# A change to a kernel

A Trainium2 kernel in raw Bass. Each change is traced through the code before it is run; then its result is given, and at the end why.

## The inputs

The reference program's inputs, by name, type and shape:

~~~text
x: float32 [8, 256, 128]
ctx_1024: float32 [8, 64, 128]
mask_1x1xSxS2_fk1: float32 [1, 1, 256, 64]
mask_BxSxS2_bk1: bool [8, 256, 64]
L0_xattn_wq: float32 [128, 128]
L0_xattn_bq: float32 [128]
L0_xattn_wk: float32 [128, 128]
L0_xattn_bk: float32 [128]
L0_xattn_wv: float32 [128, 128]
L0_xattn_bv: float32 [128]
L0_xattn_wo: float32 [128, 128]
L0_xattn_bo: float32 [128]
L0_ffn_n1_w: float32 [128]
L0_ffn_n2_w: float32 [128]
L0_ffn_wq: float32 [128, 128]
L0_ffn_wk: float32 [128, 128]
L0_ffn_wv: float32 [128, 128]
L0_ffn_wo: float32 [128, 128]
L0_ffn_qn_w: float32 [8]
L0_ffn_kn_w: float32 [8]
L0_ffn_gate_w: float32 [4, 128]
L0_ffn_e0_up: float32 [256, 128]
L0_ffn_e0_down: float32 [128, 256]
L0_ffn_e1_w1: float32 [256, 128]
L0_ffn_e1_w2: float32 [256, 128]
L0_ffn_e1_down: float32 [128, 256]
L0_ffn_e2_l1: float32 [256, 128]
L0_ffn_e2_l2: float32 [256, 256]
L0_ffn_e2_l3: float32 [256, 256]
L0_ffn_e2_l4: float32 [128, 256]
L0_ffn_e3_down: float32 [128, 128]
L0_ffn_e3_up: float32 [256, 128]
L0_ffn_e3_out: float32 [128, 256]
L1_xattn_wq: float32 [16, 128, 64]
L1_xattn_bq: float32 [16, 64]
L1_xattn_wk: float32 [16, 128, 64]
L1_xattn_bk: float32 [16, 64]
L1_xattn_wv: float32 [16, 128, 64]
L1_xattn_bv: float32 [16, 64]
L1_xattn_wo: float32 [1024, 128]
L1_xattn_bo: float32 [128]
L1_ffn_gate_w: float32 [128, 8]
L1_ffn_w1: float32 [8, 128, 512]
L1_ffn_w3: float32 [8, 128, 512]
L1_ffn_w2: float32 [8, 512, 128]
L2_xattn_Wq: float32 [128, 128]
L2_xattn_bq: float32 [128]
L2_xattn_Wk: float32 [128, 128]
L2_xattn_bk: float32 [128]
L2_xattn_Wv: float32 [128, 128]
L2_xattn_bv: float32 [128]
L2_xattn_Wo: float32 [128, 128]
L2_xattn_bo: float32 [128]
L2_ffn_Wg: float32 [8, 128]
L2_ffn_W1: float32 [8, 256, 128]
L2_ffn_W2: float32 [8, 256, 128]
L2_ffn_W3: float32 [8, 128, 256]
L3_xattn_w_cq: float32 [128]
L3_xattn_b_cq: float32 []
L3_xattn_w_c: float32 [128]
L3_xattn_b_c: float32 []
L3_xattn_w_q: float32 [128]
L3_xattn_b_q: float32 []
L3_xattn_W_l: float32 [128, 512]
L3_xattn_b_l: float32 [128]
L3_ffn_gate_w: float32 [64, 128]
L3_ffn_gate_bias: float32 [64]
L3_ffn_eg_w: float32 [64, 64, 128]
L3_ffn_eu_w: float32 [64, 64, 128]
L3_ffn_ed_w: float32 [64, 128, 64]
L3_ffn_sg_w: float32 [128, 128]
L3_ffn_su_w: float32 [128, 128]
L3_ffn_sd_w: float32 [128, 128]
~~~

## The kernel

This version passes the check below. Parts that the changes do not touch are left out, as marked.

~~~python
from contextlib import ExitStack
import concourse.bass as bass
from concourse import mybir
F32 = mybir.dt.float32
F32R = mybir.dt.float32r
BF16 = mybir.dt.bfloat16
U8 = mybir.dt.uint8
ALU = mybir.AluOpType
ACT = mybir.ActivationFunctionType
X = mybir.AxisListType.X
P = 128
B, S, D = 8, 256, 128
KEYS = 64
TILES = B * S // P
TPB = S // P
HEADS = 16
HD = D // HEADS
GROUP = 4
GROUPS = TILES // GROUP
# ... lines 20 to 22 left out
def wait(eng, sem, value):
    if not isinstance(value, int) or value > 0:
        eng.wait_ge(sem, value)
def ds(i, n):
    return bass.ds(i * n, n)
class Memory:
    def __init__(self, nc, stack, tag=""):
        self.nc, self.stack, self.tag = nc, stack, tag
    def sb(self, name, shape, dt=F32):
        return self.stack.enter_context(self.nc.sbuf_tensor(self.tag + name, shape, dt))
    def ps(self, name, cols=512):
        return self.stack.enter_context(self.nc.psum_tensor(self.tag + name, [P, cols], F32))
    def sem(self, name):
        handle = self.stack.enter_context(self.nc.semaphore(self.tag + name))
        if self.tag:
            SPENT.append(handle.num)
        return handle
SPENT = []
def clear_spent(nc):
# ... lines 42 to 47 left out
                while n < len(nums) and nums[n] == nums[0] + n:
                    n += 1
                pool.sem_clear(range(nums[0], nums[0] + n))
                nums = nums[n:]
# ... lines 52 to 58 stand in the diff
        stats = m.sb("stats", [P, TILES, 6])
        sum2, dif, ssq, mean, dif2, var, std, rstd, std2, rstd2 = (m.sb(n, [P, TILES]) for n in (
            "sum2", "dif", "ssq", "mean", "dif2", "var", "std", "rstd", "std2", "rstd2"))
        scratch = m.sb("scratch", [P, 1])
        zn = [m.sb(f"zn{i}", [P, GROUP, D]) for i in range(2)]
        ps_t = [m.ps(f"ps_t{i}") for i in range(2)]
        E = gate_w.shape[1] if gate_w is not None else 0
        ps_g = m.ps("ps_g", max(512, TILES * E)) if gate_w is not None else None
        var_ready, std_ready, rstd2_ready = m.sem("var_ready"), m.sem("std_ready"), m.sem("rstd2_ready")
        normed, turned = m.sem("normed"), m.sem("turned")
        evacuated, logits_done, high_ready = m.sem("evacuated"), m.sem("logits_done"), m.sem("high_ready")
# ... lines 70 to 73 left out
        def _(dve):
            def low_part(g):
                cols = slice(g * 512, (g + 1) * 512)
                dve.wait_ge(high_ready, g + 1)
                nc.vector.tensor_tensor(parts[1][:, cols], out_T[:, cols], parts[0][:, cols], ALU.subtract)
# ... lines 79 to 101 left out
            for g in range(GROUPS):
# ... lines 103 to 121 left out
                if parts is not None and g > 0:
                    low_part(g - 1)
            if parts is not None:
                low_part(GROUPS - 1)
            if gate_w is not None:
                dve.wait_ge(logits_done, 1)
# ... lines 128 to 133 stand in the diff
                act.wait_ge(var_ready, half + 1)
                last = nc.scalar.activation(std[:, h], var[:, h], ACT.Sqrt, scale=root[0], bias=root[1])
                if out_natural is not None:
                    last = nc.scalar.activation(std2[:, h], var[:, h], ACT.Sqrt, scale=second[0], bias=second[1])
                last.then_inc(std_ready, 1)
            for g in range(GROUPS):
# ... lines 140 to 142 left out
                if parts is not None:
                    act.wait_ge(evacuated, g + 1)
                    nc.scalar.activation(parts[0][:, g * 512:(g + 1) * 512], out_T[:, g * 512:(g + 1) * 512], ACT.Copy)\
                        .then_inc(high_ready, 1)
# ... lines 147 to 150 left out
        def _(pe):
# ... lines 152 to 168 left out
            if gate_w is not None:
                router(GROUPS - 1).then_inc(logits_done, 1)
# ... lines 171 to 181 left out
def rotate(eng, step, lags=LAGS):
# ... lines 183 to 191 left out
def project_small(nc, tag, w, zT, ctx2T, ident, qT_all, kT_all, v2_all):
    with ExitStack() as stack:
# ... lines 194 to 197 left out
        q_done, q_out, k_done, v_done = m.sem("q_done"), m.sem("q_out"), m.sem("k_done"), m.sem("v_done")
# ... lines 199 to 226 left out
def attend_small(nc, tag, x, w, qT_all, kT_all, v2_all, ident, headmask, scale, neg=None, loads=None):
    with ExitStack() as stack:
# ... lines 229 to 240 left out
        ps_t = m.ps("ps_t", 1024)
# ... lines 242 to 307 left out
        def _(act):
            act.wait_ge(zeroed, 1)
            def step(t, r, b):
                p = r % 2
                if live(t, 0) and p == 0:
                    wait(act, o_done, t - 2)
                    for half in range(2):
                        rows = slice(64 * half, 64 * half + 64)
                        out = vaug[r // 2][rows, :].rearrange("p (j c) -> p j c", c=NA + 16)
                        src = v2_all[rows, bass.ds(b, 1), :].rearrange("p a (j e d) -> p (a j) e d", e=2, d=HD)
# ... lines 318 to 404 left out
def attend_wide(nc, tag, x, w, zT, kT_all, vT_all, ident, neg, ident_b, loads=None):
    scale = 0.125
    with ExitStack() as stack:
# ... lines 408 to 418 left out
        ps_t = m.ps("ps_t", 1024)
# ... lines 420 to 559 left out
def project_self(nc, tag, w, zT, ident, q_all, k_all, v_all, eps_tile):
    HALF = TILES // 2
    with ExitStack() as stack:
# ... lines 563 to 568 left out
        ps_t = {n: [m.ps(f"ps_{n}{i}") for i in range(2)] for n in "qk"}
        (p_done, sq_ready, ms_ready, root_ready, inverse_ready, n_ready, t_done, high_ready, low_ready) = (
            m.sem(n) for n in ("p_done", "sq_ready", "ms_ready", "root_ready", "inverse_ready", "n_ready", "t_done",
                               "high_ready", "low_ready"))
# ... lines 573 to 602 left out
        def _(act):
# ... lines 604 to 613 left out
            def high(t):
                act.wait_ge(t_done, t + 1)
                for n in "qk":
                    last = nc.scalar.activation(out_of[n][:, t, :, :].rearrange("p g c -> p (g c)"),
                                                ps_t[n][t % 2][0:ROWS, :], ACT.Copy, scale=w[n + "n"][:, 0:1])
                last.then_inc(high_ready, 1)
# ... lines 620 to 643 left out
        def _(dve):
# ... lines 645 to 652 left out
            def low(t):
                dve.wait_ge(high_ready, t + 1)
                for n in "qk":
                    r = low_rows[n]
                    part = out_of[n][r, t, :, :].rearrange("p g c -> p (g c)")
# ... lines 658 to 669 left out
def attend_self(nc, tag, x2, w, q_all, k_all, v_all, ident, groupmask, causal, ident_b):
    scale = float(HD) ** -0.5
    NA = D + HEADS
    CH = 12
    with ExitStack() as stack:
# ... lines 675 to 686 left out
        ps_t = [m.ps(f"ps_t{i}") for i in range(2)]
# ... lines 688 to 703 left out
        def alive(n, lag):
            return not isinstance(n, int) or 0 <= n - lag < B * CH
# ... lines 706 to 735 left out
        def _(pool):
            def fill(b):
# ... lines 738 to 746 left out
                for kb in range(2):
                    out = vaug[kb][:, :].rearrange("p (h c) -> p h c", c=NA + HD)[:, :, 0:HD]
                    src = v_all[:, bass.ds(b * 2 + kb, 1), :].rearrange("p a (h d) -> p (a h) d", d=HD)
# ... lines 750 to 807 left out
        def _(act):
            def step(n, r, b):
# ... lines 810 to 814 left out
                if alive(n, 0):
                    act.wait_ge(sub_done, n + 1)
                    nc.scalar.activation(sm[r % 3][:, :], sm[r % 3][:, :], ACT.Exp, scale=scale).then_inc(p_ready, 1)
                if found := finishing(TURN, r, b):
# ... lines 819 to 821 left out
                    nc.scalar.activation(onT[:, :], ps_w[:, 0:P], ACT.Copy).then_inc(onT_ready, 1)
            rotate_chunks(act, step, 8)
        @block.vector
        def _(dve):
# ... lines 826 to 832 left out
            def step(n, r, b):
                if alive(n, 0):
                    heads = 4 if r < 4 else 2
                    dve.wait_ge(s_done, n + 1)
                    wait(dve, t_done, n - 2)
# ... lines 838 to 840 left out
                    nc.vector.tensor_tensor(sm[r % 3][:, :].rearrange("p (h k) -> p h k", h=heads), s3,
                                            mx[r % 2][:, 0:heads].unsqueeze(2).broadcast_to([P, heads, 512 // heads]),
                                            ALU.subtract).then_inc(sub_done, 1)
                if found := finishing(NORMALISE, r, b):
                    par, tile = found
                    dve.wait_ge(pv_done, (b if r == 7 else b - 1) * CH + (4 if par == 0 else CH))
# ... lines 847 to 853 left out
                if found := finishing(ADD, r, b):
# ... lines 855 to 857 left out
                    nc.vector.tensor_tensor(row, row, ps_w[:, P + KEEP:2 * P], ALU.add).then_inc(x_done, 1)
            rotate_chunks(dve, step, 8)
def attend_two_way(nc, tag, x, w, zT, ctxT, ctx_nat, ident, ones, many):
    with ExitStack() as stack:
# ... lines 862 to 884 left out
        (wq_ready, qrow_done, set_up, slots_ready, s_done, sub_done, exp_done, a_ready, a_turned, aT_ready,
         row_sub, row_exp, row_ready, c_done, c2q_ready, ready, o_done, x_done, bias_added) = (m.sem(n) for n in (
# ... lines 887 to 890 left out
        block.sync(many.loads)
        @block.gpsimd
        def _(pool):
            def bias(i):
                for t in range(2 * TPB):
                    row = x[:, bass.ds(i * 2 * TPB + t, 1), :].rearrange("p a b -> p (a b)")
# ... lines 897 to 909 stand in the diff
            nc.tensor.matmul(ps_q[:, :], wq_bc[:, :], ctxT[:, :], start=True, stop=True).then_inc(qrow_done, 1)
            pe.wait_ge(set_up, 1)
            with pe.Fori(0, B // 2) as i:
                for r in two:
# ... lines 914 to 931 left out
                for r in two:
                    pe.wait_ge(ready, i * 2 + r + 1)
                    for j in range(TPB):
                        cols = slice(j * P, (j + 1) * P)
                        out = ps_s[r][:, S + j * P:S + (j + 1) * P]
                        nc.tensor.matmul(out, zs[r][:, cols], w14[r][:, :], start=True, stop=False)
                        nc.tensor.matmul(out, c2q[r][:, cols], w["wl"][:, 1, :], start=False, stop=False)
                        last = nc.tensor.matmul(out, prod[r][:, cols], w["wl"][:, 2, :], start=False, stop=True)
# ... lines 940 to 946 stand in the diff
                    nc.scalar.activation(flat, flat, ACT.Exp).then_inc(exp_done, 1)
                for r in two:
                    act.wait_ge(a_turned, i * 2 + r + 1)
                    nc.scalar.activation(aT[r][:, :], ps_a[r][0:KEYS, 0:S], ACT.Copy).then_inc(aT_ready, 1)
                    act.wait_ge(row_sub, i * 2 + r + 1)
                    nc.scalar.activation(row[r][:, :], row[r][:, :], ACT.Exp).then_inc(row_exp, 1)
# ... lines 953 to 958 stand in the diff
            nc.vector.tensor_tensor(const[:, :], w["b_q"][:, 0:1], w["b_c"][:, 0:1], ALU.add).then_inc(wq_ready, 1)
            nc.vector.tensor_scalar(R[:, 0:B * KEYS], ctxT[:, :], w["w_cq"][:, 0:1], w["w_c"][:, 0:1],
                                    ALU.mult, ALU.add)
            nc.vector.memset(R[:, B * KEYS:], 0.0)
            dve.drain()
            nc.vector.tensor_tensor(const[:, :], const[:, :], w["b_cq"][:, 0:1], ALU.add)
            dve.drain()
            dve.wait_ge(qrow_done, 1)
            nc.vector.tensor_scalar(qrow[:, :], ps_q[:, :], const[:, 0:1], None, ALU.add).then_inc(set_up, 1)
            dve.drain()
            with dve.Fori(0, B // 2) as i:
# ... lines 970 to 1004 left out
                for r in two:
# ... lines 1006 to 1012 left out
                    nc.vector.tensor_tensor(prod[r][:, :], zs[r][:, :], c2q[r][:, :], ALU.mult).then_inc(ready, 1)
# ... lines 1014 to 1019 left out
def top2_gates(nc, m, dve, act_sem, dve_sem, L, e, G, E, rank, eps):
# ... lines 1021 to 1038 left out
    nc.vector.tensor_tensor(e[:, :, :], L[:, :, :], wide(mx), ALU.subtract).then_inc(dve_sem, 1)
# ... lines 1040 to 1055 left out
    nc.vector.scalar_tensor_tensor(out=s2[:, :], in0=s1[:, :], scalar=eps, in1=s2[:, :], op0=ALU.mult, op1=ALU.add)
    dve.drain()
    nc.vector.reciprocal(s2[:, :], s2[:, :])
    dve.drain()
# ... lines 1060 to 1145 stand in the diff
                        if u >= 2:
                            pe.wait_ge(h_ready, p * U + u - 1)
                        rhs = [part[:, g * 512:(g + 1) * 512] for part in z]
                        for bank, name in ((ps_a[u % 2], "w1"), (ps_b[u % 2], "w3")):
                            lhs = [part[name][e][:, f * P:(f + 1) * P] for part in (weights.high, weights.low)]
                            three_passes(nc, bank[:, :], lhs, rhs).then_inc(up_done, 1)
                        if k > 0:
                            down(k - 1, f)
                for f in range(NF):
                    down(K - 1, f)
        @block.scalar
        def _(act):
            act.wait_ge(logits_shifted, 1)
# ... lines 1159 to 1169 stand in the diff
            with dve.Fori(0, E // 2) as p:
                def add(k):
                    dve.wait_ge(down_done, p * K + k + 1)
                    for j in range(GROUP):
                        t = (k % GROUPS) * GROUP + j
                        last = nc.vector.scalar_tensor_tensor(
                            out=x[:, t, :], in0=ps_y[k % 2][:, j * D:(j + 1) * D],
# ... lines 1177 to 1192 stand in the diff
    HID = ("a0", "a1", "u0", "u1", "b0", "b1", "g0", "v0", "g1", "v1", "c0", "c1", "d0", "p0", "p1")
    ORDER = HID[:13] + ("y0", "p0", "p1", "y1", "y2", "y3")
    ACT_OPS = ("a0", "a1", "u0", "u1", "b0", "b1", "g0", "g1", "c0", "c1", "d0", "p0", "p1")
    NB = 5
# ... lines 1197 to 1200 left out
    with ExitStack() as stack:
        m = Memory(nc, stack, tag)
        h = {n: m.sb("h_" + n, [P, 512]) for n in ACT_OPS + ("m0", "m1")}
        G = m.sb("G", [P, TILES, 4])
        gate_exp = m.sb("gate_exp", [P, TILES, 4])
        ps_h = [m.ps(f"ps_h{i}") for i in range(NB)]
        ps_y = [m.ps(f"ps_y{i}") for i in range(2)]
        logits_shifted, gates_exp = m.sem("logits_shifted"), m.sem("gates_exp")
        block_done, act_done, gated_done, down_done, added = (m.sem(n) for n in (
# ... lines 1210 to 1212 left out
        def wait_for(eng, names, g):
            gated = [int(n[1]) + 1 for n in names if n[0] == "m"]
            acts = [ACT_OPS.index(n) + 1 for n in names if n[0] != "m"]
            if gated:
                eng.wait_ge(gated_done, g * 2 + max(gated))
            if acts:
                eng.wait_ge(act_done, g * len(ACT_OPS) + max(acts))
        @block.tensor
        def _(pe):
            with pe.Fori(0, GROUPS) as g:
                for name in ORDER:
                    if name in DOWN:
                        inputs, wn, e = DOWN[name]
                        pe.wait_ge(added, g * 4 + max(0, e - 1))
# ... lines 1227 to 1231 left out
                        last.then_inc(down_done, 1)
# ... lines 1233 to 1240 left out
                    cols = slice(int(name[1]) * P, int(name[1]) * P + P)
# ... lines 1242 to 1250 left out
        def _(act):
            act.wait_ge(logits_shifted, 1)
            e_flat = gate_exp[:, :, :].rearrange("p a b -> p (a b)")
            nc.scalar.activation(e_flat, e_flat, ACT.Exp).then_inc(gates_exp, 1)
            with act.Fori(0, GROUPS) as g:
                for name in ACT_OPS:
                    act.wait_ge(block_done, g * len(HID) + HID.index(name) + 1)
                    gate = name[0] == "g"
                    nc.scalar.activation(h[name][:, :], bank[name][:, :], ACT.Tanh if gate else ACT.Gelu,
                                         scale=0.5 if gate else 1.0).then_inc(act_done, 1)
        @block.vector
        def _(dve):
            top2_gates(nc, m, dve, gates_exp, logits_shifted, L, gate_exp, G, 4, rank, 1.0e-8)
            with dve.Fori(0, GROUPS) as g:
                for k in range(2):
# ... lines 1266 to 1271 left out
                    nc.vector.scalar_tensor_tensor(out=out, in0=tanh, scalar=0.5, in1=bank[f"v{k}"][:, :],
                                                   op0=ALU.mult, op1=ALU.mult).then_inc(gated_done, 1)
                for e in range(4):
                    dve.wait_ge(down_done, g * 4 + e + 1)
                    for j in range(GROUP):
                        row = x2[:, bass.ds(g * GROUP + j, 1), KEEP:D].rearrange("p a b -> p (a b)")
                        last = nc.vector.scalar_tensor_tensor(
                            out=row, in0=ps_y[e % 2][:, j * D + KEEP:(j + 1) * D],
                            scalar=G[:, bass.ds(g * GROUP + j, 1), e], in1=row, op0=ALU.mult, op1=ALU.add)
                    last.then_inc(added, 1)
                    dve.drain()
            nc.vector.tensor_tensor(x[:, :, :], x[:, :, :], x2[:, :, :], ALU.add)
# ... lines 1284 to 1311 stand in the diff
def experts_many(nc, tag, x, z, L, bias, weights, ident):
    E, W, GRP = 64, 64, 8
    ALL = E + 2
    CE = 6
    CH = ALL // CE
    NC = CE * W
    NBK = NC // P
    SENTINEL = 3.0e38
    PAIR = 2 * CH
    with ExitStack() as stack:
        m = Memory(nc, stack, tag)
# ... lines 1323 to 1329 stand in the diff
        cand = m.sb("cand", [P, TILES, ALL])
        rest = m.sb("rest", [P, TILES, ALL])
        top = m.sb("top", [P, TILES, 8])
        den = m.sb("den", [P, TILES])
        ps_a = [m.ps(f"ps_a{i}") for i in range(2)]
# ... lines 1335 to 1344 stand in the diff
                step(c, c, 0)
            with eng.Fori(1, TILES // 2) as i:
                for c in range(PAIR):
                    step(i * PAIR + c, c, i)
            for c in range(lags):
                step(TILES * CH + c, c, TILES // 2)
        def alive(n, lag):
            return not isinstance(n, int) or 0 <= n - lag < TILES * CH
        def back(c, lag):
            return (c - lag) % PAIR
        @block.tensor
        def _(pe):
            def step(n, c, i):
# ... lines 1358 to 1364 stand in the diff
                if alive(n, 0):
                    if c % CH == 0:
                        pe.wait_ge(z_ready, i * 2 + c // CH + 1)
                    wait(pe, h_ready, n - 1)
                    cols = slice(c % CH * NC, (c % CH + 1) * NC)
                    lhs = [part[:, :] for part in zs[c // CH]]
                    three_passes(nc, ps_a[c % 2][:, 0:NC], lhs, [w[:, cols] for w in weights.gate]).then_inc(a_done, 1)
# ... lines 1372 to 1384 stand in the diff
        def _(act):
            act_in = L[:, :, :].rearrange("p a b -> p (a b)")
            nc.scalar.activation(act_in, act_in, ACT.Sigmoid).then_inc(scores_ready, 1)
            def step(n, c, i):
                if alive(n, 0):
                    act.wait_ge(a_done, n + 1)
                    wait(act, h_ready, n - 1)
                    nc.scalar.activation(s[c % 2][:, :], ps_a[c % 2][:, 0:NC], ACT.Silu).then_inc(s_ready, 1)
                if alive(n, 2):
# ... lines 1394 to 1400 stand in the diff
            def tokens(tile, slot):
                for part in range(2):
                    last = nc.gpsimd.tensor_copy(zs[slot][part][:, :], z[part][:, ds(tile, P)])
                last.then_inc(z_ready, 1)
            tokens(0, 0)
            tokens(1, 1)
            pool.wait_ge(gates_ready, 1)
            def step(n, c, i):
                pool.wait_ge(h_ready, n + 1)
                h3 = h[c % 2][:, :].rearrange("p (e i) -> p e i", i=W)
                gate = G[:, bass.ds(i * 2 + c // CH, 1), c % CH * CE:(c % CH + 1) * CE].rearrange("p a b -> p (a b)")
                nc.gpsimd.tensor_tensor(h3, h3, gate.unsqueeze(2).broadcast_to([P, CE, W]), ALU.mult)\
                    .then_inc(g_ready, 1)
            for c in range(CH + 2):
                step(c, c, 0)
            with pool.Fori(1, TILES // 2) as i:
                n0 = i * PAIR - PAIR
                pool.wait_ge(b_done, n0 + CH)
# ... lines 1419 to 1421 left out
                for c in range(CH + 2):
                    if c == 2:
                        pool.wait_ge(b_done, n0 + PAIR)
# ... lines 1425 to 1429 left out
        def _(dve):
            flat = lambda a: a.rearrange("p a b -> p (a b)")
            dve.wait_ge(scores_ready, 1)
# ... lines 1433 to 1464 left out
            nc.vector.tensor_tensor(G[:, :, 0:E], rest[:, :, 0:E],
                                    den[:, :].unsqueeze(2).broadcast_to([P, TILES, E]), ALU.mult)
            nc.vector.memset(G[:, :, E:ALL], 1.0).then_inc(gates_ready, 1)
            def step(n, c, i):
                if alive(n, 0):
                    dve.wait_ge(s_ready, n + 1)
                    dve.wait_ge(b_done, n + 1)
# ... lines 1472 to 1477 stand in the diff
                    row = x[:, bass.ds(i * 2 if half == 0 else i * 2 - 1, 1), :].rearrange("p a b -> p (a b)")
                    nc.vector.tensor_tensor(row, row, ps_y[half][:, 0:D], ALU.add).then_inc(added, 1)
            rotate_chunks(dve, step, 3)
def arrive(nc, sem, value):
    with nc.Block() as block:
        @block.sync
        def _(sp):
            sp.wait_ge(sem, value)
def build(nc, A, out, stages=99):
    with ExitStack() as top:
        m = Memory(nc, top)
        x = m.sb("x", [P, TILES, D])
        zT = m.sb("zT", [P, TILES * P])
        ident = m.sb("ident", [P, P])
        headmask = m.sb("headmask", [P, HEADS])
        rank = m.sb("rank", [P, 8])
        groupmask = m.sb("groupmask", [ROWS, HG])
        ones = m.sb("ones", [1, P])
        zero = m.sb("zero", [P, 1])
        eps = m.sb("eps", [P, 3])
        logits = {E: m.sb(f"logits{E}", [P, TILES, E]) for E in (4, 8)}
# ... lines 1499 to 1510 left out
        x_loaded = [m.sem(f"x_loaded{g}") for g in range(GROUPS)]
        ident_loaded, first_loaded, soon_loaded, later_loaded = (m.sem(n) for n in (
            "ident_loaded", "first_loaded", "soon_loaded", "later_loaded"))
        stored = m.sem("stored")
        root_ln, root_rms = (1.0, eps[:, 0:1]), (1.0, eps[:, 1:2])
# ... lines 1516 to 1550 left out
        with nc.Block() as block:
            @block.sync
            def _(sp):
                for g in range(GROUPS):
# ... lines 1555 to 1557 left out
                    if g == 0:
                        sp.dma_start(ident[:, :], A["ident"]).then_inc(ident_loaded, 16)
# ... lines 1560 to 1571 left out
        idn, hm = ident[:, :], headmask[:, :]
        def finish():
            with nc.Block() as block:
                @block.sync
                def _(sp):
                    sp.dma_start(out.rearrange("(t p) d -> p t d", p=P), x[:, :, :]).then_inc(stored, 16)
                    sp.wait_ge(stored, 16)
        normalise(nc, "n0_", x, idn, root_ln, zT, arrived=x_loaded, ident_loaded=ident_loaded, then=ACT.Exp,
                  loads=load(first, first_loaded))
        with ExitStack() as stack:
            ms = Memory(nc, stack, "su_")
            ps_c = ms.ps("ps_c")
            turned, masked, copied = ms.sem("turned"), ms.sem("masked"), ms.sem("copied")
# ... lines 1585 to 1638 left out
        if stages >= 4:
            with ExitStack() as stack:
                mw = Memory(nc, stack, "w1_")
                weights = StreamedExperts(nc, mw, zero[:, 0:1], 8, 4, A["L1w1"], A["L1w3"], A["L1w2"])
# ... lines 1643 to 1645 left out
                experts_gated(nc, "e1_", x, z, logits[8], rank, weights)
        early.close()
        clear_spent(nc)
        if stages >= 5:
            normalise(nc, "n6_", x, idn, root_ln, zT, then=ACT.Exp)
            with ExitStack() as stack:
                ml = Memory(nc, stack, "a2_")
# ... lines 1653 to 1658 stand in the diff
                weights = StreamedExperts(nc, mw, zero[:, 0:1], 8, 2, A["L2w1"], A["L2w3"], A["L2w2"])
# ... lines 1660 to 1673 stand in the diff
            experts_many(nc, "e3_", x, z, logits[64], bias3[:, :], many, idn)
        finish()
def lay_out(i):
    import numpy as np
    c = lambda a: np.ascontiguousarray(a)
    rows = lambda v: c(np.broadcast_to(v.reshape(1, -1), (P, v.size)))
    col = lambda v: c(v.reshape(-1, 1))
    split = lambda a: c(a.reshape(-1, P, a.shape[-1]).transpose(1, 0, 2))
    f = {k: np.asarray(v) for k, v in i.items()}
    a = {"x": f["x"].reshape(-1, D), "ctx": f["ctx_1024"].reshape(-1, D),
# ... lines 1684 to 1688 left out
         "rank": np.tile(np.arange(8, 0, -1, dtype=np.float32), (P, 1)),
# ... lines 1690 to 1710 left out
    down = lambda w: c(w.reshape(8, -1, P, D).transpose(0, 2, 1, 3).reshape(8, P, -1))
# ... lines 1712 to 1723 left out
    down = np.concatenate([f["L3_ffn_ed_w"].transpose(0, 2, 1).reshape(-1, D), f["L3_ffn_sd_w"].T])
# ... lines 1725 to 1738 left out
~~~

## The check

Each version is built for the chip and then run in the instruction-level simulator with its race detector on. The run must end, and the outputs must be finite and agree with the reference within bounds. A version can fail by a data race, a semaphore race, a deadlock, NaN or inf, wrong values, a read of memory that it has not written, or a refusal by the build. The simulator fills memory that was never written with NaN and refuses most reads of bytes that still belong to an earlier tile. The race detector takes semaphore waits and drains, with what follows from them, as order. Queue order serves between TensorE's matmuls and transposes, except in the row-tile case below; on another engine it does not order a compute instruction's write after an earlier compute instruction's read, whatever the distance. It also counts as data races, when nothing orders them, two engines on one PSUM bank and 32-partition quadrant, reads included; two matmuls from different row tiles of one tiling mode into one bank and quadrant; and two Pool instructions in which different Q7 cores both read or both write the same 16 partitions, the cores being counted from each operand's start partition. A wait on an engine's compute instruction covers its earlier compute instructions. Most reads of SBUF or PSUM bytes last written under another tensor's name are refused, padding included.

## Change 1, to the kernel above

~~~diff
--- before.py
+++ after.py
@@ -52,7 +52,7 @@
     SPENT.clear()
 def normalise(nc, tag, src, ident, root, out_T, center=True, second=None, out_natural=None, channel_scale=1.0,
               gate_w=None, logits=None, arrived=None, ident_loaded=None, then=None, loads=None, parts=None,
-              meanwhile=None):
+              meanwhile=None, before=None):
     HALF = TILES // 2
     with ExitStack() as stack:
         m = Memory(nc, stack, tag)
@@ -128,6 +128,8 @@
                 nc.vector.tensor_copy(logits[:, :, :], ps_g[:, 0:TILES * E].rearrange("p (a b) -> p a b", b=E))
         @block.scalar
         def _(act):
+            if before is not None:
+                before(act)
             nc.scalar.activation(scratch[:, :], root[1], ACT.Sqrt)
             for half in range(2):
                 h = slice(half * HALF, (half + 1) * HALF)
@@ -897,13 +899,14 @@
                     last = nc.gpsimd.tensor_tensor(row, row, w["b_l"][:, :], ALU.add)
                 last.then_inc(bias_added, 1)
             with pool.Fori(0, B // 2) as i:
+                pool.wait_ge(many.high_made, i + 1)
                 pool.wait_ge(x_done, i * 2)
                 for r in two:
                     nc.gpsimd.tensor_copy(zs[r][:, :], zT[:, ds(i * 2 + r, S)])
                     nc.gpsimd.tensor_copy(cn[r][:, :], ctx_nat[:, bass.ds(i * 2 + r, 1), :]
                                           .rearrange("p a b -> p (a b)")).then_inc(slots_ready, 1)
                 bias(i)
-                many.split(pool, i)
+                many.make_low(pool, i)
         @block.tensor
         def _(pe):
             pe.wait_ge(wq_ready, 1)
@@ -940,7 +943,7 @@
                     last.then_inc(o_done, 1)
         @block.scalar
         def _(act):
-            with act.Fori(0, B // 2) as i:
+            def pair(i):
                 for r in two:
                     act.wait_ge(sub_done, i * 2 + r + 1)
                     flat = a[r][:, :, :].rearrange("p a b -> p (a b)")
@@ -953,6 +956,10 @@
                 for r in two:
                     act.wait_ge(c_done, i * 2 + r + 1)
                     nc.scalar.activation(c2q[r][:, :], ps_c[r][:, 0:S], ACT.Copy).then_inc(c2q_ready, 1)
+            with act.Fori(0, B // 2 - 1) as i:
+                pair(i)
+                many.make_high(act, i + 1)
+            pair(B // 2 - 1)
         @block.vector
         def _(dve):
             nc.vector.tensor_copy(wq_bc[:, :], w["w_q"][:, 0:1].broadcast_to([P, P]))
@@ -1060,86 +1067,113 @@
     nc.vector.tensor_tensor(G[:, :, :], sel[:, :, :], wide(s2), ALU.mult)
     dve.drain()
 class StreamedExperts:
+    NAMES = ("w1", "w3", "w2")
     def __init__(self, nc, m, zero, E, NF, w1, w3, w2):
-        self.zero = zero
-        self.nc, self.E, self.NF, self.src = nc, E, NF, (w1, w3, w2)
-        self.raw = {n: [m.sb(f"{n}_{i}", [P, NF * P]) for i in range(2)] for n in ("w1", "w3", "w2")}
-        self.high = {n: [m.sb(f"{n}h_{i}", [P, NF * P], F32R) for i in range(2)] for n in ("w1", "w3")}
-        self.low = {n: [m.sb(f"{n}l_{i}", [P, NF * P], F32R) for i in range(2)] for n in ("w1", "w3")}
+        self.nc, self.zero, self.E, self.NF, self.src = nc, zero, E, NF, (w1, w3, w2)
+        slots = lambda n, dt: [m.sb(f"{n}_{i}", [P, NF * P], dt) for i in range(2)]
+        self.raw = {n: slots(n, F32) for n in self.NAMES}
+        self.high = {n: slots(n + "h", F32R) for n in self.NAMES}
+        self.low = {n: slots(n + "l", F32R) for n in self.NAMES}
         self.loaded = [m.sem(f"w_loaded{i}") for i in range(2)]
         self.low_made = m.sem("low_made")
     def load(self, sp, p, e):
-        for name, src in zip(("w1", "w3", "w2"), self.src):
+        for name, src in zip(self.NAMES, self.src):
             sp.dma_start(self.raw[name][e][:, :], src[bass.ds(p * 2 + e, 1)].rearrange("a p n -> p (a n)"))\
                 .then_inc(self.loaded[e], 16)
-    def split(self, pool, p, e):
-        pool.wait_ge(self.loaded[e], p * 48 + 48)
-        for name in ("w1", "w3"):
-            self.nc.gpsimd.tensor_tensor(self.high[name][e][:, :], self.raw[name][e][:, :],
-                                         self.zero.broadcast_to([P, self.NF * P]), ALU.add)
-        pool.drain()
-        for name in ("w1", "w3"):
-            last = self.nc.gpsimd.tensor_tensor(self.low[name][e][:, :], self.raw[name][e][:, :],
-                                                self.high[name][e][:, :], ALU.subtract)
-        last.then_inc(self.low_made, 1)
+    def split_step(self, pool, e, i):
+        name = self.NAMES[i % 3]
+        raw, high, low = (w[name][e][:, :] for w in (self.raw, self.high, self.low))
+        if i < 3:
+            self.nc.gpsimd.tensor_tensor(high, raw, self.zero.broadcast_to([P, self.NF * P]), ALU.add)
+            return
+        if i == 3:
+            pool.drain()
+        last = self.nc.gpsimd.tensor_tensor(low, raw, high, ALU.subtract)
+        if i == 5:
+            last.then_inc(self.low_made, 1)
     def first_loads(self, sp):
         for e in range(2):
             self.load(sp, 0, e)
     def first_splits(self, pool):
         for e in range(2):
-            self.split(pool, 0, e)
+            pool.wait_ge(self.loaded[e], 48)
+            for i in range(6):
+                self.split_step(pool, e, i)
 def three_passes(nc, out, lhs, rhs, start=True, stop=True):
-    nc.tensor.matmul(out, lhs[1], rhs[0], start=start, stop=False)
-    nc.tensor.matmul(out, lhs[0], rhs[1], start=False, stop=False)
-    return nc.tensor.matmul(out, lhs[0], rhs[0], start=False, stop=stop)
-def experts_gated(nc, tag, x, z, L, rank, weights):
+    nc.tensor.matmul(out, lhs[1], rhs[0], start=start, stop=False, skip_group_check=True)
+    nc.tensor.matmul(out, lhs[0], rhs[1], start=False, stop=False, skip_group_check=True)
+    return nc.tensor.matmul(out, lhs[0], rhs[0], start=False, stop=stop, skip_group_check=True)
+def experts_gated(nc, tag, x, z, L, rank, weights, then_load=None):
     E, NF = weights.E, weights.NF
     U = 2 * GROUPS * NF
     K = 2 * GROUPS
+    RING = 4
     with ExitStack() as stack:
         m = Memory(nc, stack, tag)
         s = [m.sb(f"s{i}", [P, 512]) for i in range(2)]
-        h = [m.sb(f"h{i}", [P, NF, 512]) for i in range(2)]
+        h = [m.sb(f"h{i}", [P, 512]) for i in range(RING)]
+        h_high = [m.sb(f"h_high{i}", [P, NF, 512], F32R) for i in range(2)]
+        h_low = [m.sb(f"h_low{i}", [P, NF, 512], F32R) for i in range(2)]
         G = m.sb("G", [P, TILES, E])
         e_gates = m.sb("e_gates", [P, TILES, E])
         ps_a = [m.ps(f"ps_a{i}") for i in range(2)]
         ps_b = [m.ps(f"ps_b{i}") for i in range(2)]
         ps_y = [m.ps(f"ps_y{i}") for i in range(2)]
         logits_shifted, gates_exp = m.sem("logits_shifted"), m.sem("gates_exp")
-        up_done, s_ready, h_ready, down_done, added = (m.sem(n) for n in (
-            "up_done", "s_ready", "h_ready", "down_done", "added"))
+        up_done, s_ready, h_ready, high_ready, low_even, low_odd, down_done, added = (m.sem(n) for n in (
+            "up_done", "s_ready", "h_ready", "high_ready", "low_even", "low_odd", "down_done", "added"))
         block = stack.enter_context(nc.Block())
+        def wait_low(eng, p, u):
+            eng.wait_ge(low_even if u % 2 == 0 else low_odd, p * (U // 2) + u // 2 + 1)
+        def low_part(engine, u):
+            k, f = u // NF, u % NF
+            return engine.tensor_tensor(h_low[k % 2][:, f, :], h[u % RING][:, :], h_high[k % 2][:, f, :], ALU.subtract)
         @block.sync
         def _(sp):
             with sp.Fori(1, E // 2) as p:
                 for e in range(2):
-                    sp.wait_ge(down_done, p * K - K + (e + 1) * GROUPS)
+                    sp.wait_ge(weights.low_made, p * 2 - 1 + e)
                     weights.load(sp, p, e)
+            if then_load is not None:
+                then_load(sp)
         @block.gpsimd
         def _(pool):
-            with pool.Fori(1, E // 2) as p:
-                for e in range(2):
-                    pool.wait_ge(up_done, p * 2 * U - 2 * U + (e + 1) * U)
-                    weights.split(pool, p, e)
+            steps = 6 // (3 * NF // 2)
+            def one_pass(p, second, next_first):
+                for u in range(1, U, 2):
+                    k, f = u // NF, u % NF
+                    pool.wait_ge(high_ready, p * U + u + 1)
+                    low_part(nc.gpsimd, u).then_inc(low_odd, 1)
+                    for e, wanted, at in ((1, second, 0), (0, next_first, GROUPS + 1)):
+                        if not wanted or not at <= k < at + 3:
+                            continue
+                        if k == at and f == 1:
+                            pool.wait_ge(weights.loaded[e], p * 48 + (48 if e == 1 else 96))
+                            pool.wait_ge(down_done, p * K + (0 if e == 1 else GROUPS))
+                        for i in range(steps):
+                            weights.split_step(pool, e, ((k - at) * NF // 2 + f // 2) * steps + i)
+            one_pass(0, False, True)
+            with pool.Fori(1, E // 2 - 1) as p:
+                one_pass(p, True, True)
+            one_pass(E // 2 - 1, True, False)
         @block.tensor
         def _(pe):
             with pe.Fori(0, E // 2) as p:
                 def down(k, f):
-                    if f == 0:
-                        if k >= 2:
-                            pe.wait_ge(added, p * K + k - 1)
-                    pe.wait_ge(h_ready, p * U + k * NF + f + 1)
-                    w2 = weights.raw["w2"][k // GROUPS]
+                    if f == 0 and k >= 2:
+                        pe.wait_ge(added, p * K + k - 1)
+                    wait_low(pe, p, k * NF + f)
+                    e = k // GROUPS
+                    rhs = [w["w2"][e][:, f * D:(f + 1) * D] for w in (weights.high, weights.low)]
                     for j in range(GROUP):
-                        last = nc.tensor.matmul(ps_y[k % 2][:, j * D:(j + 1) * D], h[k % 2][:, f, j * P:(j + 1) * P],
-                                                w2[:, f * D:(f + 1) * D], start=f == 0 and j == 0, stop=f == NF - 1,
-                                                skip_group_check=True)
+                        lhs = [part[k % 2][:, f, j * P:(j + 1) * P] for part in (h_high, h_low)]
+                        last = three_passes(nc, ps_y[k % 2][:, j * D:(j + 1) * D], lhs, rhs, f == 0 and j == 0,
+                                            f == NF - 1)
                     if f == NF - 1:
                         last.then_inc(down_done, 1)
                 for k in range(K):
                     e, g = k // GROUPS, k % GROUPS
                     if g == 0:
-                        pe.wait_ge(weights.loaded[e], p * 48 + 48)
                         pe.wait_ge(weights.low_made, p * 2 + e + 1)
                     for f in range(NF):
                         u = k * NF + f
@@ -1159,11 +1193,20 @@
             e_flat = e_gates[:, :, :].rearrange("p a b -> p (a b)")
             nc.scalar.activation(e_flat, e_flat, ACT.Exp).then_inc(gates_exp, 1)
             with act.Fori(0, E // 2) as p:
+                def high(u):
+                    k, f = u // NF, u % NF
+                    act.wait_ge(h_ready, p * U + u + 1)
+                    if k >= 2 and f == 0:
+                        act.wait_ge(down_done, p * K + k - 1)
+                    nc.scalar.activation(h_high[k % 2][:, f, :], h[u % RING][:, :], ACT.Copy).then_inc(high_ready, 1)
                 for u in range(U):
                     act.wait_ge(up_done, p * 2 * U + 2 * u + 1)
                     if u >= 2:
                         act.wait_ge(h_ready, p * U + u - 1)
                     nc.scalar.activation(s[u % 2][:, :], ps_a[u % 2][:, :], ACT.Silu).then_inc(s_ready, 1)
+                    if u > 0:
+                        high(u - 1)
+                high(U - 1)
         @block.vector
         def _(dve):
             top2_gates(nc, m, dve, gates_exp, logits_shifted, L, e_gates, G, E, rank, 0.0)
@@ -1177,16 +1220,18 @@
                             scalar=G[:, t, bass.ds(p * 2 + k // GROUPS, 1)], in1=x[:, t, :],
                             op0=ALU.mult, op1=ALU.add)
                     last.then_inc(added, 1)
-                for k in range(K):
-                    for f in range(NF):
-                        u = k * NF + f
-                        dve.wait_ge(s_ready, p * U + u + 1)
-                        dve.wait_ge(up_done, p * 2 * U + 2 * u + 2)
-                        if k >= 2 and f == 0:
-                            dve.wait_ge(down_done, p * K + k - 1)
-                        nc.vector.tensor_tensor(h[k % 2][:, f, :], s[u % 2][:, :], ps_b[u % 2][:, :], ALU.mult)\
-                            .then_inc(h_ready, 1)
-                    if k > 0:
+                for u in range(U):
+                    k, f = u // NF, u % NF
+                    dve.wait_ge(s_ready, p * U + u + 1)
+                    dve.wait_ge(up_done, p * 2 * U + 2 * u + 2)
+                    if u >= RING:
+                        wait_low(dve, p, u - RING)
+                    nc.vector.tensor_tensor(h[u % RING][:, :], s[u % 2][:, :], ps_b[u % 2][:, :], ALU.mult)\
+                        .then_inc(h_ready, 1)
+                    if u % 2 == 1:
+                        dve.wait_ge(high_ready, p * U + u)
+                        low_part(nc.vector, u - 1).then_inc(low_even, 1)
+                    if f == NF - 1 and k > 0:
                         add(k - 1)
                 add(K - 1)
 def experts_mixed(nc, tag, x, x2, w, zT, L, rank):
@@ -1284,28 +1329,28 @@
 class ManyExperts:
     PIECES = 4
     def __init__(self, nc, m, cols, eg, eu, ed):
-        self.nc, self.src, self.ed_src = nc, (eg, eu), ed
+        self.nc, self.src = nc, (eg, eu, ed)
         self.piece = cols // self.PIECES
-        self.raw = [m.sb(n, [P, self.piece]) for n in ("eg_raw", "eu_raw")]
-        self.gate = [m.sb(n, [P, cols], F32R) for n in ("eg_high", "eg_low")]
-        self.up = [m.sb(n, [P, cols], F32R) for n in ("eu_high", "eu_low")]
-        self.down = m.sb("ed", [P, cols // P, D])
-        self.loaded, self.low_made, self.down_loaded = (m.sem(n) for n in ("loaded", "low_made", "down_loaded"))
+        self.raw = [m.sb(n + "_raw", [P, self.piece]) for n in ("eg", "eu", "ed")]
+        self.loaded, self.high_made, self.low_made = (m.sem(n) for n in ("loaded", "high_made", "low_made"))
+    def make_room(self, m):
+        self.gate, self.up, self.down = self.parts = [
+            [m.sb(n + part, [P, self.piece * self.PIECES], F32R) for part in ("_high", "_low")]
+            for n in ("eg", "eu", "ed")]
     def load_piece(self, sp, i):
         for raw, src in zip(self.raw, self.src):
             sp.dma_start(raw[:, :], src[:, bass.ds(i * self.piece, self.piece)]).then_inc(self.loaded, 16)
     def loads(self, sp):
-        self.load_piece(sp, 0)
-        sp.dma_start(self.down[:, :, :].rearrange("p a b -> p (a b)"), self.ed_src).then_inc(self.down_loaded, 16)
         with sp.Fori(1, self.PIECES) as i:
             sp.wait_ge(self.low_made, i)
             self.load_piece(sp, i)
-    def split(self, pool, i):
-        pool.wait_ge(self.loaded, i * 32 + 32)
-        for raw, (high, _) in zip(self.raw, (self.gate, self.up)):
-            self.nc.gpsimd.tensor_copy(high[:, bass.ds(i * self.piece, self.piece)], raw[:, :])
-        pool.drain()
-        for raw, (high, low) in zip(self.raw, (self.gate, self.up)):
+    def make_high(self, act, i):
+        act.wait_ge(self.loaded, i * 48 + 48)
+        for raw, (high, _) in zip(self.raw, self.parts):
+            last = self.nc.scalar.activation(high[:, bass.ds(i * self.piece, self.piece)], raw[:, :], ACT.Copy)
+        last.then_inc(self.high_made, 1)
+    def make_low(self, pool, i):
+        for raw, (high, low) in zip(self.raw, self.parts):
             cols = bass.ds(i * self.piece, self.piece)
             last = self.nc.gpsimd.tensor_tensor(low[:, cols], raw[:, :], high[:, cols], ALU.subtract)
         last.then_inc(self.low_made, 1)
@@ -1323,7 +1368,7 @@
         zs = [[m.sb(f"zs_{part}{i}", [P, P], F32R) for part in ("high", "low")] for i in range(2)]
         s = [m.sb(f"s{i}", [P, NC]) for i in range(2)]
         h = [m.sb(f"h{i}", [P, NC]) for i in range(2)]
-        hT = [m.sb(f"hT{i}", [P, NC]) for i in range(2)]
+        hT_high, hT_low = ([m.sb(f"hT_{part}{i}", [P, NC], F32R) for i in range(2)] for part in ("high", "low"))
         G = m.sb("G", [P, TILES, ALL])
         grp = m.sb("grp", [P, TILES, 12])
         grp_rest = m.sb("grp_rest", [P, TILES, 12])
@@ -1335,10 +1380,10 @@
         ps_b = [m.ps(f"ps_b{i}") for i in range(2)]
         ps_t = [m.ps(f"ps_t{i}") for i in range(2)]
         ps_y = [m.ps(f"ps_y{i}") for i in range(2)]
-        (scores_ready, gates_ready, z_ready, a_done, b_done, s_ready, h_ready, g_ready, t_done, hT_ready,
-         down_done, added) = (m.sem(n) for n in (
+        (scores_ready, gates_ready, z_ready, a_done, b_done, s_ready, h_ready, g_ready, t_done,
+         hT_high_ready, hT_low_ready, down_done, added) = (m.sem(n) for n in (
              "scores_ready", "gates_ready", "z_ready", "a_done", "b_done", "s_ready", "h_ready", "g_ready",
-             "t_done", "hT_ready", "down_done", "added"))
+             "t_done", "hT_high_ready", "hT_low_ready", "down_done", "added"))
         block = stack.enter_context(nc.Block())
         def rotate_chunks(eng, step, lags):
             for c in range(PAIR):
@@ -1358,7 +1403,7 @@
                 if alive(n, 2):
                     k = back(c, 2)
                     pe.wait_ge(g_ready, n - 1)
-                    wait(pe, hT_ready, n - 3)
+                    wait(pe, hT_low_ready, n - 3)
                     for j in range(NBK):
                         last = nc.tensor.transpose(ps_t[k % 2][:, j * P:(j + 1) * P], h[k % 2][:, j * P:(j + 1) * P], ident)
                     last.then_inc(t_done, 1)
@@ -1372,13 +1417,14 @@
                     three_passes(nc, ps_b[c % 2][:, 0:NC], lhs, [w[:, cols] for w in weights.up]).then_inc(b_done, 1)
                 if alive(n, 3):
                     k = back(c, 3)
-                    pe.wait_ge(hT_ready, n - 2)
+                    pe.wait_ge(hT_low_ready, n - 2)
                     if k % CH == 0:
                         wait(pe, added, i * 2 + k // CH - 1)
                     for j in range(NBK):
-                        last = nc.tensor.matmul(ps_y[k // CH][:, 0:D], hT[k % 2][:, j * P:(j + 1) * P],
-                                                weights.down[:, NBK * (k % CH) + j, :],
-                                                start=k % CH == 0 and j == 0, stop=k % CH == CH - 1 and j == NBK - 1)
+                        at = NBK * (k % CH) + j
+                        last = three_passes(nc, ps_y[k // CH][:, 0:D], [hT[k % 2][:, j * P:(j + 1) * P] for hT in (hT_high, hT_low)],
+                                            [w[:, at * D:(at + 1) * D] for w in weights.down],
+                                            k % CH == 0 and j == 0, k % CH == CH - 1 and j == NBK - 1)
                     last.then_inc(down_done, 1)
             rotate_chunks(pe, step, 3)
         @block.scalar
@@ -1394,7 +1440,8 @@
                     act.wait_ge(t_done, n - 1)
                     k = back(c, 2)
                     wait(act, down_done, n - 3)
-                    nc.scalar.activation(hT[k % 2][:, :], ps_t[k % 2][:, 0:NC], ACT.Copy).then_inc(hT_ready, 1)
+                    nc.scalar.activation(hT_high[k % 2][:, :], ps_t[k % 2][:, 0:NC], ACT.Copy)\
+                        .then_inc(hT_high_ready, 1)
             rotate_chunks(act, step, 3)
         @block.gpsimd
         def _(pool):
@@ -1472,6 +1519,11 @@
                     wait(dve, t_done, n - 1)
                     nc.vector.tensor_tensor(h[c % 2][:, :], s[c % 2][:, :], ps_b[c % 2][:, 0:NC], ALU.mult)\
                         .then_inc(h_ready, 1)
+                if alive(n, 2):
+                    k = back(c, 2)
+                    dve.wait_ge(hT_high_ready, n - 1)
+                    nc.vector.tensor_tensor(hT_low[k % 2][:, :], ps_t[k % 2][:, 0:NC], hT_high[k % 2][:, :],
+                                            ALU.subtract).then_inc(hT_low_ready, 1)
                 if alive(n, 3) and back(c, 3) % CH == CH - 1:
                     half = back(c, 3) // CH
                     dve.wait_ge(down_done, n - 2)
@@ -1653,6 +1705,7 @@
                 qT_all, kT_all, v2_all = ml.sb("qT", [P, TILES * P]), ml.sb("kT", [P, B * KEYS]), ml.sb("v2", [P, B, D])
                 project_small(nc, "p2_", small2, zT, ctx2T, idn, qT_all, kT_all, v2_all)
                 attend_small(nc, "t2_", x, small2, qT_all, kT_all, v2_all, idn, hm, HD ** -0.5)
+        many = ManyExperts(nc, m, 66 * 64, A["L3eg"], A["L3eu"], A["L3ed"])
         if stages >= 6:
             with ExitStack() as stack:
                 mw = Memory(nc, stack, "w2_")
@@ -1660,14 +1713,13 @@
                 z = [mw.sb(n, [P, TILES * P], F32R) for n in ("z_high", "z_low")]
                 normalise(nc, "n7_", x, idn, root_ln, zT, gate_w=gate2, logits=logits[8], then=ACT.Exp, parts=z,
                           loads=weights.first_loads, meanwhile=weights.first_splits)
-                experts_gated(nc, "e2_", x, z, logits[8], rank, weights)
+                experts_gated(nc, "e2_", x, z, logits[8], rank, weights, lambda sp: many.load_piece(sp, 0))
         clear_spent(nc)
-        many = ManyExperts(nc, m, 66 * 64, A["L3eg"], A["L3eu"], A["L3ed"])
+        many.make_room(m)
         if stages >= 7:
-            normalise(nc, "n8_", x, idn, root_ln, zT, then=ACT.Exp)
+            normalise(nc, "n8_", x, idn, root_ln, zT, then=ACT.Exp, before=lambda act: many.make_high(act, 0))
             attend_two_way(nc, "t3_", x, two_way, zT, ctxT, ctx_nat, idn, ones[:, :], many)
         if stages >= 8:
-            arrive(nc, many.down_loaded, 16)
             z = [m.sb(n, [P, TILES * P], F32R) for n in ("z_high", "z_low")]
             logits[64] = m.sb("logits64", [P, TILES, 64])
             normalise(nc, "n9_", x, idn, root_ln, zT, gate_w=gate3, logits=logits[64], then=ACT.Sigmoid, parts=z)
~~~

### Trace

1. Hunks in order.
- `normalise`: new argument `before`, called first in the ACT block.
- `attend_two_way` Pool: waits `high_made`; `many.split` becomes `make_low`.
- `attend_two_way` ACT: body becomes `pair(i)`, run for i = 0..2 with `make_high(act, i + 1)` after each, then `pair(3)`.
- `StreamedExperts`: w2 also gets F32R high and low; the split becomes six `split_step`s.
- `three_passes`: `skip_group_check=True`.
- `experts_gated`: ring `h` of 4, `h_high`/`h_low`, semaphores `high_ready`, `low_even`, `low_odd`; new Pool, PE, ACT and DVE schedules; `then_load`.
- `ManyExperts`: `ed` is split too; semaphores `loaded`, `high_made`, `low_made`; `make_room`.
- `experts_many`: `hT` becomes `hT_high` (ACT) and `hT_low` (DVE); down product in three passes.
- `build`: `many` is made before stage 6, with room after `clear_spent`; `arrive` is dropped.

2. Split counts. GROUPS = 4, K = 8; U = 32 for NF = 4 and 16 for NF = 2. `steps = 6 // (3 * NF // 2)` is 1 or 2. NF = 4: f = 1, 3 over three k give i = 0,1 / 2,3 / 4,5. NF = 2: f = 1 alone gives two steps per k, again 0..5. `low_made` is 2 after `first_splits`, 3 after pass 0, 5 and 7 after passes 1 and 2, 8 after pass 3. PE needs `p * 2 + e + 1`, at most 8. The counts agree.

3. Raw slots. Sync waits `low_made >= p * 2 - 1 + e`: 1, 2, then 3, 4, then 5, 6, so each raw slot is reloaded only after its own low subtraction. Pool waits `p * 48 + 96` for piece p+1 in slot 0 and `p * 48 + 48` for piece p in slot 1; piece j ends at 48(j+1). Each wait is for every DMA issued so far on that semaphore, and the next load follows it through `low_made`, so partial counts cannot mix.

4. Can a split overwrite weights PE still reads? Slot 1 in pass p waits `down_done >= p * K`, all of pass p-1. Slot 0 waits `p * K + 4`, the downs of k = 0..3, which follow the slot-0 ups on PE. The drain at i == 3 puts the highs before the lows that read them. This closes.

5. Low halves. DVE makes even u after `dve.wait_ge(high_ready, p * U + u)` with u odd, so highs 0..u-1 exist. Pool makes odd u after `p * U + u + 1`. `wait_low` asks for `p * (U // 2) + u // 2 + 1`, the right ordinal for either parity. A low implies its high, and the high implies `h`, so PE in `down` sees all three written. Each semaphore has one incrementing engine.

6. Slot reuse. `h[u % 4]` is rewritten after `wait_low(dve, p, u - RING)`. At the start of a later pass that guard is absent. Could DVE overwrite `h[3]` under Pool's last low? DVE first waits `up_done` of the new pass; PE issued that up after `down(K - 1, NF - 1)`, which waited on the low of u = U-1 and, through the earlier downs, the others. Closed. ACT `high(0)` of a new pass comes after `up_done` for u = 1, hence after the old downs. Within a pass it waits `down_done >= p * K + k - 1`, which is down k-2. DVE and Pool lows inherit that through `high_ready`.

7. `ps_y` in a new pass: `down(0, 0)` has no `added` wait. It waits `low_even` for u = 0, a DVE instruction later than DVE's `add(K - 1)` of the old pass, and the check lets that wait cover earlier ones. `down(1, 0)` waits for u = NF, even too. With f = 0, j = 0 as the only start, later j columns find cleared bits, so their first pass overwrites and the next two add, per the PSUM page of the Trainium skill.

8. Deadlock in the gated loop. At u = k·NF + 1, ACT does `high(k * NF)`, needing down k-2, which PE issued during the ups of k-1. Those downs need lows of k-2, already past on DVE; on Pool they need their highs through `high_ready`, and the loads and downs of step 3 and step 4. Pool at k = 5 needs down 3, issued in the k = 4 ups. DVE `add(k - 1)` needs `down(k - 1, NF - 1)`, whose odd low is Pool's, and the even lows of k-1, which DVE issued earlier. No cycle.

9. `ManyExperts` chain. `load_piece(sp, 0)` fills raw in e2, `loaded` reaching 48; n8's ACT waits 48 and sets `high_made` to 1. Pool at i waits `i + 1`, subtracts, and `low_made` becomes i+1. Sync loads piece i+1; ACT after `pair(i)` waits `(i + 1) * 48 + 48`. Pool at i needs nothing from ACT beyond `make_high(act, i)`, and from DVE `x_done >= 2i`, so `make_low(i)` can run while pair i runs. Four pieces end at `low_made` 4. Pool's low follows ACT's read of raw, so the reload is ordered.

10. Does `clear_spent` after stage 6 wipe `many.loaded`? `many` uses the untagged top `m`, and only `if self.tag:` appends to SPENT. A recycled number would matter, but many tagged blocks already run between clears, so a number returned before clearing would carry a stale value in those blocks; the allocator's code is not printed. Some doubt remains, though nothing printed points to a clash.

11. `experts_many`, step n. ACT writes `hT_high` of chunk n-2 after `t_done` n-1 and `down_done` n-3. DVE waits `hT_high_ready` n-1, so the two never read one `ps_t` bank together. PE rewrites that bank for chunk n-2 after `hT_low_ready` n-3, meaning chunk n-4 is done. PE down n-3 waits `hT_low_ready` n-2. DVE's `hT_low` write inherits `down_done` n-3 from ACT. DVE at n needs ACT at n, which needs PE's transposes and up at n; PE's closing down needs DVE only at n-1. In the tail n = 176 to 178 run only the lag parts and the counts hold. DVE has one PSUM input; `h_low` on Pool uses SBUF only.

12. Layout and space. `ed` is 33·128 = 4224 columns, four pieces of 1056, and `at * D` addresses the same blocks as before. All six parts come from ACT or Pool outputs in F32R. Many grows from 92,928 to 114,048 bytes per partition, and e1 by about 32 KiB; the persistent tensors are left out, so the total cannot be formed.

13. Weighing: no fault was met. The riskiest new access is the reuse of `h`, `h_high` and `h_low` across passes, closed by `wait_low(pe, p, k * NF + f)` ahead of the next pass's `up_done`. What remains is unseen space and semaphore allocation. The forecast is a pass.

Verdict before the run: it passes the check (chance of passing: 77 in 100).

### Result

The version passed the check.

## Why change 1 passed

A near version deadlocked:

~~~text
DeadlockException: Deadlock detected!
simulate(): machine quiescent with 7 timeline(s) still parked — deadlock:
  Core 0: PE waits for PL, PL waits for ACT, ACT waits for PE.
  The program has branches, so an instruction said to be still to come may never run.
  Core 0: PE is stuck at I-5071 (RegisterAlu, just before kernel.py:1103): w1_low_made (Sem219) is 3 and must be >= 4. PL I-4651 (TensorTensor, kernel.py:1091) would add 1, but comes 1 instruction after I-4650, where PL is stuck; 2 more instructions would add to it.
[cut]
~~~

From that version to this one:

~~~diff
--- before.py
+++ after.py
@@ -1145,5 +1145,5 @@
                     pool.wait_ge(high_ready, p * U + u + 1)
                     low_part(nc.gpsimd, u).then_inc(low_odd, 1)
-                    for e, wanted, at in ((1, second, 1), (0, next_first, GROUPS + 1)):
+                    for e, wanted, at in ((1, second, 0), (0, next_first, GROUPS + 1)):
                         if not wanted or not at <= k < at + 3:
                             continue
~~~

The tightest place is `pe.wait_ge(weights.low_made, p * 2 + e + 1)`, because Pool makes the new weights between its `low_part` steps. Each such step waits `high_ready` for its own u. ACT runs `high(u - 1)` only after the `up_done` wait of unit u, so high(u) needs PE's up of u + 1.

With the passing `at` of 0 and NF = 4, slot 1's six split steps fall in k = 0..2 and the last comes at u = 11. It needs high(11), hence up 12, which PE issues before its wait at k = 4 (u = 16).

With `at` of 1 the last step comes at u = 15. Pool then waits for high(15), ACT for up 16, and PE for `low_made` before up 16. That is the message's cycle: PE waits for PL, PL for ACT, ACT for PE. `w1_low_made` is 3 and must reach 4, which is p = 1, e = 1 (2 from the first splits, 1 from pass 0). I-4651 is the split that would add 1; I-4650, where PL is stuck, is likely the `low_part` of u = 15.

Slot 0's split may end at u = 31, since `high(U - 1)` needs no further up. The rule comes from the code: no weight split may sit behind a unit whose high needs the up that waits for it.

On a chip. No chip run of this version is shown, and a pass in the simulator leaves that open.

The trace in hindsight. The forecast was right. Steps 2, 3 and 8 carried the parts that matter: the split counts, the load waits and the deadlock check. Step 8 did not join PE's `low_made` wait to Pool's `high_ready` wait ahead of the last split step, the one margin that the near version lost; its "No cycle" holds, but without that link. Step 10 rested on an unprinted allocator, and step 12 on a space total that could not be formed. The result settles both for this build and simulation.

To carry over. When weight preparation is interleaved into an engine's per-unit work, find the unit holding its last step, and check that this unit's own waits do not need the product that waits for those weights, including any one-unit lag on a third engine.
